# A change to a kernel

A Trainium2 kernel in raw Bass. Each change is traced through the code before it is run; then its result is given, and at the end why.

## The inputs

From the reference program:

~~~python
kernel_name = 'mk_xattn_ffn_d1_seqx_r8_581a45'
~~~

The reference program's inputs, by name, type and shape:

~~~text
x: float32 [16, 128, 256]
ctx_2048: float32 [16, 128, 256]
L0_xattn_theta_w: float32 [64, 128]
L0_xattn_theta_b: float32 [64]
L0_xattn_phi_w: float32 [64, 128]
L0_xattn_phi_b: float32 [64]
L0_xattn_g_w: float32 [64, 128]
L0_xattn_g_b: float32 [64]
L0_xattn_ln_gamma: float32 [64, 256]
L0_xattn_ln_beta: float32 [64, 256]
L0_xattn_out_w: float32 [128, 64]
L0_xattn_out_b: float32 [128]
L0_ffn_Wg: float32 [16, 256]
L0_ffn_W1: float32 [16, 176, 256]
L0_ffn_W3: float32 [16, 176, 256]
L0_ffn_W2: float32 [16, 256, 176]
L0_ffn_Ws1: float32 [352, 256]
L0_ffn_Ws3: float32 [352, 256]
L0_ffn_Ws2: float32 [256, 352]
~~~

## The kernel

This version passes the check below. Parts that the changes do not touch are left out, as marked.

~~~python
from contextlib import ExitStack
import numpy as np
import concourse.bass as bass
from concourse import mybir
ALU = mybir.AluOpType
ACT = mybir.ActivationFunctionType
AX = mybir.AxisListType
F32 = mybir.dt.float32
F16 = mybir.dt.float16
I32 = mybir.dt.int32
U32 = mybir.dt.uint32
P = 128
B = 16
T = 256
L = 64
NE = 16
# ... lines 17 to 21 left out
TOPK = 4
EPS = 1e-5
WS = 64.0
REGION = B * P + P
NT = (B * P * TOPK + NE * (P - 1)) // P + 1
NT += -NT % 8
SLOTS = NE * REGION
# ... lines 29 to 31 left out
WU = W13 + W2
ROW32 = T + 2 * NE
ROW = 2 * ROW32
TOKENS = B * P
COLS = {}
_at = 0
for _n, _w in (("ident", P), ("mean", P), ("lower", NG * NG), ("rank", TOPK * NE), ("carry", 4 * NE),
               ("base", NE), ("first", B), ("pad", 1), ("tau", 1), ("half", NE), ("gamma", 2 * L), ("beta", 2 * L), ("gb", 2 * L),
               ("thw", L), ("phw", L), ("gw", L), ("wg", 2 * NE), ("outw", P), ("thb", 1), ("phb", 1)):
    COLS[_n] = (_at, _at + _w)
    _at += _w
# ... lines 43 to 49 stand in the diff
            return stack.enter_context(nc.sbuf_tensor(name, shape, dt))
        def sem(name):
            return stack.enter_context(nc.semaphore(name))
        def span(at, n):
            return slice(at, at + n) if isinstance(at, int) else bass.ds(at, n)
        def wait(eng, s, n):
            if not isinstance(n, int) or n > 0:
                eng.wait_ge(s, n)
# ... lines 58 to 62 left out
        def c(name, rows=P):
            a, b = COLS[name]
            return par[0:rows, a:b]
        small_at = COLS["thw"][0]
        def small(name, part, rows=P):
            a, b = COLS[name]
            return small16[0:rows, part, a - small_at:b - small_at]
        x_all = sb("x_all", [P, B * T])
# ... lines 71 to 76 stand in the diff
        wst2 = sb("wst2", [FC, 2, 2 * T])
        small16 = sb("small16", [P, 2, SMALL], F16)
        xn16 = sb("xn16", [P, 2, 2, T], F16)
        ctx16 = sb("ctx16", [P, 2, 2, T], F16)
        st1 = sb("st1", [P, B, 6])
        mv1 = sb("mv1", [P, B, 2])
# ... lines 83 to 106 left out
        Q = 4
# ... lines 108 to 113 left out
        score = sb("score", [P, Q * NE])
# ... lines 115 to 123 left out
        sel = sb("sel", [P, Q * NE])
        sel16 = sb("sel16", [P, Q * NE], F16)
        cum = sb("cum", [P, Q * NE])
        base = sb("base", [P, NE])
        pad_rows = sb("pad_rows", [P, ROW32])
        slot = sb("slot", [P, Q * NE])
        onek = sb("onek", [P, Q * TOPK * NE])
        slot_f = sb("slot_f", [P, B * TOPK])
        slot_k = sb("slot_k", [P, B * TOPK], U32)
        cnt = sb("cnt", [P, NE])
        cnt_i = sb("cnt_i", [P, NE], I32)
        nt_a = sb("nt_a", [P, NE])
        nt_i = sb("nt_i", [P, NE], I32)
        nt_s = sb("nt_s", [P, NE], I32)
        nt_f = sb("nt_f", [P, NE])
        ntc = sb("ntc", [P, NE])
        ones_e = sb("ones_e", [P, NE])
        full = sb("full", [P, NE])
        before = sb("before", [P, NE])
        te = sb("te", [P, 1])
        first_t = sb("first_t", [P, 1])
# ... lines 145 to 153 stand in the diff
        hT = sb("hT", [FC, 2, 4 * P], F16)
# ... lines 155 to 174 stand in the diff
        ctx_in_s = [sem("ctx_in0"), sem("ctx_in1")]
        par_in, wst_in0, wst_in1 = sem("par_in"), sem("wst_in0"), sem("wst_in1")
        x_in = [sem(f"x_in{i}") for i in range(4)]
        wst_in = [wst_in0, wst_in1]
        names = ("stat_done aggr_done r1_eps r1_done small_hi small_lo base_set xn_ready xhi_ready xlo_ready "
                 "chi_ready clo_ready hrlo_ready xc_ready th_mm ph_mm thph_ready g_mm g_ready s_mm max_ready "
# ... lines 181 to 185 left out
                 "rank one_hot weights_set slots slots_by_rank slots_sum dest_set sel_ready pre_mm pre_read "
                 "slot_ready scattered zero_set counts_ready "
                 "table_v tab_set tab_mm table_ready tails_in out_written acc_v meta_set").split()
        S = {n: sem(n) for n in names}
        part_in = [sem(f"part_in{n}") for n in range(B // CB)]
        acc_done = sem("acc_done")
        FFN = "xt_mm xt_ready up_mm silu_ready h_ready hhi_ready hlo_ready ht_mm hT_ready dn_mm y_ready".split()
        SH = {n: sem(f"sh_{n}") for n in FFN}
        EX = {n: sem(f"ex_{n}") for n in FFN}
        LAG = {"hlo_ready": 3, "hT_ready": 3}
        RS = {n: [sem(f"ex_{n}{m}") for m in range(RING)] for n in LAG}
        def ring_count(name, t, rel=None):
            if isinstance(t, int):
                return 16 * (t // RING + 1) + (16 if t % RING >= RING - LAG[name] else 0)
            m = rel % RING
            return 4 * (t - m) + 16 + (16 if m >= RING - LAG[name] else 0)
        y_out = [sem(f"y_out{m}") for m in range(YR)]
        xt_in = [sem(f"xt_in{m}") for m in range(MR)]
        meta_in = [sem(f"meta_in{m}") for m in range(RING)]
# ... lines 205 to 211 left out
        def pipeline(eng, step, shared_step, between=None):
            between = between or (lambda stage, n: None)
            for s in range(FIRST):
                step(s, s % 4)
                between("A", s)
            with eng.Fori(FIRST, B - 3, 4) as i:
# ... lines 218 to 223 left out
        def shared_units(eng, shared_step, first, last, unroll, between):
            for b in range(first, first + unroll):
                for u in range(2):
                    shared_step(b, u, first, last)
                    between("S", 2 * b + u)
            if first + unroll < last:
                with eng.Fori(first + unroll, last) as b:
                    for u in range(2):
                        shared_step(b, u, first, last)
            for u in range(2):
                shared_step(last, u, first, last)
                between("S", 2 * last + u)
        def tile(s, v, lag, part, count=B):
            if not isinstance(s, int) or 0 <= s - lag < count:
                part(s - lag, (v - lag) % 4)
# ... lines 239 to 245 stand in the diff
                step(s, s, None)
            with eng.Fori(2 * RING, NT - BODY + 1, BODY) as i:
                for v in range(BODY):
                    if v % RING == 0:
                        r = eng.snap(4 * (i + v) + 16)
                    step(i + v, v, r)
            for s in range(NT, NT + lags):
                step(s, s % MR + MR, None)
        def load_four(eng, ap, top):
            _, values = nc.values_load_multi_w_load_instructions(
                ap, engines=(eng.engine,), min_val=0, max_val=top,
                skip_runtime_bounds_check_because="made on the chip from counts of tokens, within the bounds for any input")
            return values
        class TileValues:
            def __init__(self, eng, table, top):
                self.eng, self.table, self.top, self.of = eng, table, top, {}
            def load(self, t, at):
                self.of.update(zip(range(at, at + 4), load_four(self.eng, self.table[0:1, span(t, 4)], self.top)))
        def has(s, lag):
            return not isinstance(s, int) or 0 <= s - lag < NT
        def shared(n, lag, first, last):
            return not isinstance(n, int) or 2 * first <= n - lag < 2 * last
        U, H, Y = [TP, GP], [SP_, PT], [TS, HO]
# ... lines 269 to 272 left out
        def _(sp):
# ... lines 274 to 285 left out
            def load_weights(e, j):
                wait(sp, S["wl_ready"], e - 1)
                sp.dma_start(wst13[:, j, :], w13_in[span(e, 1), :, :].rearrange("a p f -> (a p) f")).then_inc(wst_in[j], 16)
                sp.dma_start(wst2[:, j, :], w2_in[span(e, 1), :, :].rearrange("a p f -> (a p) f")).then_inc(wst_in[j], 16)
            for e in range(2):
                load_weights(e, e)
            with sp.Fori(2, NU - 1, 2) as e:
                load_weights(e, 0)
                load_weights(e + 1, 1)
            sp.wait_ge(S["zero_set"], 1)
            sp.dma_start(scatter_rows[SLOTS:SLOTS + P, :], pad_rows[:, :]).then_inc(S["tails_in"], 16)
            sp.wait_ge(S["counts_ready"], 1)
            for e in range(0, NE, 4):
                counts = load_four(sp, cnt_i[0:1, e:e + 4], TOKENS)
                for j in range(4):
                    sp.dma_start(scatter_rows[bass.ds(counts[j] + (e + j) * REGION, P), :], pad_rows[:, :]).then_inc(S["tails_in"], 16)
            sp.wait_ge(S["tails_in"], 16 * (NE + 1))
            sp.wait_ge(S["scattered"], 16 * B * TOPK)
            sp.wait_ge(S["table_ready"], 1)
            def load_tile(t, m, r):
                if not isinstance(t, int) or t >= MR:
                    sp.wait_ge(EX["up_mm"], t - MR + 1)
                sp.dma_start_transpose(xT[:, m, :, :], scatter_rows[bass.ds(r, P), 0:T].bitcast(F16)).then_inc(xt_in[m], 16)
            for t in range(MR):
                if t % 4 == 0:
                    first = load_four(sp, row_i[:, t:t + 4], SLOTS)
                load_tile(t, t, first[t % 4])
            with sp.Fori(MR, NT - MR + 1, MR) as t:
                for m in range(MR):
                    if m % 4 == 0:
                        first = load_four(sp, row_i[:, span(t + m, 4)], SLOTS)
                    load_tile(t + m, m, first[m % 4])
            for m in range(YR):
                sp.wait_ge(y_out[m], 16 * NT // YR)
            rv = ranked[0:TOPK * TOKENS, :].rearrange("(k b p) t -> k p b t", k=TOPK, p=P)
            ov = out.rearrange("b p t -> p b t")
            for n in range(B // CB):
                for k in range(TOPK):
                    sp.dma_start(part(n, k).rearrange("p (b t) -> p b t", t=T), rv[k][:, CB * n:CB * n + CB, :]).then_inc(part_in[n], 16)
            for n in range(B // CB):
                sp.wait_ge(acc_done, n + 1)
                sp.dma_start(ov[:, CB * n:CB * n + CB, :],
                             x_all[:, CB * n * T:CB * (n + 1) * T].rearrange("p (b t) -> p b t", t=T)).then_inc(S["out_written"], 16)
            sp.wait_ge(S["out_written"], 16 * B // CB)
        @block.scalar
        def _(act):
            A = nc.scalar.activation
            act.wait_ge(par_in, 32)
            def weights_high(s, u):
                j = u % 2
                act.wait_ge(wst_in[j], 16 * s + 32 - 16 * j)
                A(w[:, span(s * WU, 2 * UP1)], wst13[:, j, :], ACT.Copy, scale=WS)
                A(w[0:FC, span(s * WU + W13, 2 * T)], wst2[:, j, :], ACT.Copy, scale=WS).then_inc(S["wh_ready"], 1)
            def theta_phi(b, u):
# ... lines 340 to 342 left out
                wait(act, S["s_mm"], b - 1)
                A(th[:, j, :], TP[0:L, 0:T], ACT.Identity, bias=c("thb", L), scale=1 / WS)
                A(ph[:, j, :], TP[0:L, T:2 * T], ACT.Identity, bias=c("phb", L), scale=1 / WS).then_inc(S["thph_ready"], 1)
            def exps(b, u):
                j = u % 2
                act.wait_ge(S["max_ready"], b + 1)
                wait(act, S["pt_mm"], b - 1)
                wait(act, S["rs_ready"], b - 1)
                for h in range(2):
                    i = A(p_sb[:, j, h * T:(h + 1) * T], SP_[:, h * T:(h + 1) * T], ACT.Exp,
                          bias=nmax[:, j, h:h + 1], accum_out=psums[:, j, h:h + 1])
                i.then_inc(S["p_ready"], 1)
            def copy_pT(b, u):
                j = u % 2
                act.wait_ge(S["pt_mm"], b + 1)
                wait(act, S["t_mm"], b - 1)
                A(pT[:, j, :], PT, ACT.Copy).then_inc(S["pt_ready"], 1)
            def relu(b, u):
                j = u % 2
                act.wait_ge(S["ht_mm"], b + 1)
                wait(act, S["o_mm"], b - 1)
                A(hr16[0:L, j, 0, :], HO[0:L, 0:T], ACT.Relu).then_inc(S["hr_ready"], 1)
            def high(b, u):
                j = u % 2
                act.wait_ge(S["xn2_ready"], b + 1)
                A(rows_all[:, span(b * ROW, T)], xn2[:, j, :], ACT.Copy).then_inc(S["hi_ready"], 1)
            def normalised_high(b, u):
                act.wait_ge(S["xn_ready"], b + 1)
                wait(act, S["g_mm"], b - 1)
                wait(act, S["ph_mm"], b - 1)
                A(xn16[:, u % 2, 0, :], xn[:, u % 2, :], ACT.Copy).then_inc(S["xhi_ready"], 1)
            def context_high(b, u):
                if isinstance(b, int) and b in (0, 4):
                    act.wait_ge(ctx_in_s[b // 4], 16)
                wait(act, S["th_mm"], b - 1)
                A(ctx16[:, u % 2, 0, :], ctx_all[:, span(b * T, T)], ACT.Copy).then_inc(S["chi_ready"], 1)
            def copy_xT(b, u):
                act.wait_ge(S["xt_mm"], b + 1)
                A(xT_all[:, span(b * 4 * P, 4 * P)], XB16, ACT.Copy).then_inc(S["xt_ready"], 1)
            def route_exp(b0):
                act.wait_ge(S["route_z"], b0 + 4)
                A(qe[:, :], qz[:, :], ACT.Exp).then_inc(S["route_e"], 4)
# ... lines 385 to 395 left out
            def gate(G, n, j):
                act.wait_ge(G["up_mm"], n + 1)
                A(silu[:, j, :], U[j][:, 0:NF], ACT.Silu, scale=1 / WS).then_inc(G["silu_ready"], 1)
            def hidden_high(G, n, j):
                act.wait_ge(G["h_ready"], n + 1)
                wait(act, G["ht_mm"], n - 1)
                A(hh[:, j, 0:NF], hid[:, j, :], ACT.Copy).then_inc(G["hhi_ready"], 1)
            def sstep(b, u, first, last):
                n = 2 * b + u
                if shared(n, 0, first, last):
                    gate(SH, n, u)
                if shared(n, 1, first, last):
                    act.wait_ge(SH["ht_mm"], n)
                    wait(act, SH["dn_mm"], n - 2)
                    A(hT[:, 1 - u, :], H16[1 - u], ACT.Copy).then_inc(SH["hT_ready"], 1)
                if shared(n, 0, first, last):
                    hidden_high(SH, n, u)
            def between(stage, n):
# ... lines 414 to 449 stand in the diff
            expert_pipeline(act, estep)
            shared_units(act, sstep, B1, B, 1, lambda stage, n: None)
        @block.tensor
        def _(pe):
            mm, tr = nc.tensor.matmul, nc.tensor.transpose
# ... lines 455 to 457 left out
            def wparts(to, name, of, rows=P):
                for n, (wpart, part) in enumerate(((0, 0), (0, 1), (1, 0))):
                    i = mm(to, small(name, wpart, rows), of[:, part, :], start=n == 0, stop=n == 2)
                return i
            def theta(b, u):
                pe.wait_ge(S["clo_ready"], b + 1)
                wait(pe, S["thph_ready"], b)
# ... lines 465 to 468 left out
            def project_g(b, u):
                pe.wait_ge(S["xlo_ready"], b + 1)
                wait(pe, S["g_ready"], b)
# ... lines 472 to 476 left out
            def scores(b, u):
                j = u % 2
                pe.wait_ge(S["thph_ready"], b + 1)
                wait(pe, S["p_ready"], b)
# ... lines 481 to 483 left out
            def transpose_p(b, u):
                j = u % 2
                pe.wait_ge(S["p_ready"], b + 1)
                wait(pe, S["pt_ready"], b)
# ... lines 488 to 491 left out
            def attend(b, u):
# ... lines 493 to 495 left out
                wait(pe, S["gmv_done"], b)
# ... lines 497 to 505 left out
            def transpose_h(b, u):
                j = u % 2
                pe.wait_ge(S["hpre_ready"], b + 1)
                wait(pe, S["xr_ready"], b)
# ... lines 510 to 517 left out
            def transpose_rows(b, u):
                pe.wait_ge(S["lo_ready"], b + 1)
                wait(pe, S["xt_ready"], b)
                for k in range(4):
                    i = tr(XB16[:, k * P:(k + 1) * P], rows_all[:, span(b * ROW + k * P, P)], ident16)
                i.then_inc(S["xt_mm"], 1)
            def router(b, u):
                pe.wait_ge(S["xt_ready"], b + 1)
                wait(pe, S["lg_ready"], b)
                if u == AFTER_COUNT % 4 and (not isinstance(b, int) or b >= AFTER_COUNT):
                    pe.wait_ge(S["pre_read"], b - AFTER_COUNT + 4)
                for k in range(4):
                    for w in range(2):
                        i = mm(LB[:, u * NE:(u + 1) * NE], xT_all[:, span((b * 4 + k) * P, P)],
# ... lines 532 to 556 left out
            def up(done, j, xt, wcol):
                for k in range(2):
                    for wpart, part in ((0, 0), (0, 1), (1, 0)):
                        i = mm(U[j][:, 0:UP1], xt(2 * part + k), w[:, span(wcol + (2 * wpart + k) * UP1, UP1)],
# ... lines 561 to 566 left out
            def down(done, j, y, wcol, start, stop):
                for k in range(2):
                    for wpart, part in ((0, 0), (0, 1), (1, 0)):
                        i = mm(y[:, 0:T], hT[:, j, (2 * part + k) * P:(2 * part + k + 1) * P],
                               w[0:FC, span(wcol + W13 + (2 * wpart + k) * T, T)],
                               start=start and k == 0 and (wpart, part) == (0, 0), stop=stop and k == 1 and wpart == 1)
                i.then_inc(done, 1)
            def sstep(b, u, first, last):
# ... lines 575 to 580 left out
                if shared(n, 0, first, last):
                    wait(pe, SH["h_ready"], n - 1)
                    up(SH["up_mm"], u, lambda k: xT_all[:, span((b * 4 + k) * P, P)], u * WU)
                if shared(n, 1, first, last):
                    pe.wait_ge(SH["hlo_ready"], n)
                    wait(pe, SH["hT_ready"], n - 2)
                    transpose_hidden(SH["ht_mm"], 1 - u)
                if shared(n, 2, first, last):
                    if u == 0:
                        wait(pe, SH["y_ready"], b - 1)
                    pe.wait_ge(SH["hT_ready"], n - 1)
                    down(SH["dn_mm"], u, Y[0], u * WU, start=u == 0, stop=u == 1)
            def transpose_table():
                pe.wait_ge(S["tab_set"], 1)
                for n in range(3):
                    i = tr(LB[0:1, 256 + n * NT:256 + (n + 1) * NT], tab[0:NT, n:n + 1], ident[0:NT, 0:NT])
# ... lines 597 to 605 left out
            pe.wait_ge(SH["y_ready"], B1)
            for name in ("xr_ready", "xt_ready", "pre_read"):
                pe.wait_ge(S[name], B)
            weights = TileValues(pe, exp_i, (NU - 1) * WU)
            def estep(s, step_v, r):
                v = step_v % RING
                k = (v + 1) % 2
                def ready(name, lag):
                    t = s - lag
                    pe.wait_ge(RS[name][(v - lag) % RING], ring_count(name, t) if r is None else r)
                if r is not None and step_v == 0 or r is None and s == NT:
                    weights.load(s - 4, step_v - 4)
                if has(s, 0) and step_v % 4 == 0:
                    weights.load(s, step_v)
                if has(s, 3):
                    ready("hlo_ready", 3)
                    transpose_hidden(EX["ht_mm"], k)
                if has(s, 1):
                    m = (step_v - 1) % MR
                    pe.wait_ge(xt_in[m], 2 * (s - 1 - m) + 16)
                    wait(pe, EX["h_ready"], s - 2)
                    up(EX["up_mm"], k, lambda q: xT[:, m, q, :], weights.of[step_v - 1])
                if has(s, 3):
                    ready("hT_ready", 3)
                    if r is None and s >= NT:
                        pe.wait_ge(EX["y_ready"], s - 4)
                    down(EX["dn_mm"], k, Y[k], weights.of[step_v - 3], start=True, stop=True)
            expert_pipeline(pe, estep)
            pe.wait_ge(EX["y_ready"], NT)
            shared_units(pe, sstep, B1, B, 1, lambda stage, n: None)
# ... lines 636 to 642 stand in the diff
                for b in range(4 * n, 4 * n + 4):
                    V.bn_stats(st1[:, b, :], x_all[:, b * T:(b + 1) * T]).then_inc(S["stat_done"], 1)
                for b in range(4 * n, 4 * n + 4):
                    dve.wait_ge(S["stat_done"], b + 1)
                    V.bn_aggr(mv1[:, b, :], st1[:, b, :]).then_inc(S["aggr_done"], 1)
            V.memset(pad_rows[:, :], 0.0).then_inc(S["meta_set"], 1)
            V.memset(hr16[L:L + 1, :, 0, :], 1.0)
            V.memset(hr16[L:L + 1, :, 1, :], 0.0)
            stats1(0)
            dve.wait_ge(par_in, 32)
            for name, lag in LAG.items():
# ... lines 654 to 660 stand in the diff
            dve.wait_ge(S["small_hi"], 1)
            V.scalar_tensor_tensor(small16[:, 1, :], small32, WS, small16[:, 0, :], ALU.mult, ALU.subtract).then_inc(S["small_lo"], 1)
            def normalise(b, u):
                j = u % 2
                if isinstance(b, int) and b in R1_WAITS:
                    dve.wait_ge(S["r1_done"], R1_WAITS[b])
                wait(dve, S["xlo_ready"], b - 1)
                V.tensor_scalar(xn[:, j, :], x_all[:, span(b * T, T)], mv1[:, span(b, 1), 0:1].rearrange("p a c -> p (a c)"),
                                r1[:, span(b, 1)], ALU.subtract, ALU.mult).then_inc(S["xn_ready"], 1)
# ... lines 670 to 672 left out
            def values(b, u):
                j = u % 2
                dve.wait_ge(S["g_mm"], b + 1)
                wait(dve, S["t_mm"], b - 1)
                V.scalar_tensor_tensor(g_sb[:, j, :], GP[:, 0:2 * L], 1 / WS, c("gb"), ALU.mult, ALU.add).then_inc(S["g_ready"], 1)
            def row_max(b, u):
                j = u % 2
                dve.wait_ge(S["s_mm"], b + 1)
                wait(dve, S["p_ready"], b - 1)
# ... lines 682 to 686 left out
            def attended(b, u):
# ... lines 688 to 690 left out
                V.tensor_tensor(tx[:, j, :].rearrange("p (h l) -> p h l", h=2), TS[:, 0:2 * L].rearrange("p (h l) -> p h l", h=2),
                                rsum[:, j, :].unsqueeze(2).broadcast_to([P, 2, L]), ALU.mult).then_inc(S["tx_ready"], 1)
# ... lines 693 to 700 left out
            def latent_moments(b, u):
                j = u % 2
                dve.wait_ge(S["ta_done"], b + 1)
                V.scalar_tensor_tensor(tmv[:, j, 1:2], tmv[:, j, 0:1], tmv[:, j, 0:1], tmv[:, j, 1:2], ALU.mult, ALU.add).then_inc(S["tmv_ready"], 1)
# ... lines 705 to 707 left out
            def latent_var(b, u):
                j = u % 2
                dve.wait_ge(S["gmv_done"], b + 1)
                wait(dve, S["trs_ready"], b - 1)
                V.scalar_tensor_tensor(vneg[:, j:j + 1], gmv[:, j, 0:1], gmv[:, j, 0:1], gmv[:, j, 1:2],
                                       ALU.mult, ALU.subtract).then_inc(S["vneg_ready"], 1)
            def latent_centre(b, u):
                j = u % 2
                V.scalar_tensor_tensor(tx[:, j, :], tx[:, j, :], gmv[:, j, 0:1], c("gamma"), ALU.subtract, ALU.mult).then_inc(S["hc_done"], 1)
            def latent_out(b, u):
# ... lines 718 to 720 left out
                wait(dve, S["ht_mm"], b - 1)
                V.scalar_tensor_tensor(hpre[:, j, :], tx[:, j, :], trs[:, j:j + 1], c("beta"), ALU.mult, ALU.add).then_inc(S["hpre_ready"], 1)
            def residual(b, u):
                dve.wait_ge(S["o_mm"], b + 1)
                dve.wait_ge(S["xc_ready"], b + 1)
                xs = x_all[:, span(b * T, T)]
                V.scalar_tensor_tensor(xs, HO[:, T:2 * T], 1 / WS, xs, ALU.mult, ALU.add).then_inc(S["xr_ready"], 1)
            def stats2(b, u):
                dve.wait_ge(S["xr_ready"], b + 1)
                own_wait(dve)
                V.bn_stats(st2[:, u % 2, :], x_all[:, span(b * T, T)]).then_inc(S["st2_done"], 1)
            def aggr2(b, u):
                dve.wait_ge(S["st2_done"], b + 1)
                wait(dve, S["r2_ready"], b - 1)
                own_wait(dve)
                V.bn_aggr(mv2[:, u % 2, :], st2[:, u % 2, :]).then_inc(S["mv2_ready"], 1)
            def normalise2(b, u):
                j = u % 2
                dve.wait_ge(S["r2_ready"], b + 1)
                wait(dve, S["lo_ready"], b - 1)
                V.tensor_scalar(xn2[:, j, :], x_all[:, span(b * T, T)], mv2[:, j, 0:1], r2[:, j:j + 1],
                                ALU.subtract, ALU.mult).then_inc(S["xn2_ready"], 1)
            def logits(b, u):
                dve.wait_ge(S["l_mm"], b + 1)
                V.tensor_scalar(lg[:, u * NE:(u + 1) * NE], LB[:, u * NE:(u + 1) * NE], 1 / WS, None, ALU.mult).then_inc(S["lg_ready"], 1)
            def weights_low(s, u):
                j = u % 2
                dve.wait_ge(S["wh_ready"], s + 1)
                V.scalar_tensor_tensor(w[:, span(s * WU + 2 * UP1, 2 * UP1)], wst13[:, j, :], WS,
                                       w[:, span(s * WU, 2 * UP1)], ALU.mult, ALU.subtract)
                V.scalar_tensor_tensor(w[0:FC, span(s * WU + W13 + 2 * T, 2 * T)], wst2[:, j, :], WS,
                                       w[0:FC, span(s * WU + W13, 2 * T)], ALU.mult, ALU.subtract).then_inc(S["wl_ready"], 1)
            def bc(a, n):
                return a.unsqueeze(2).broadcast_to([P, a.shape[1], n])
            def by_k(a):
                return rows3(a, NE).unsqueeze(2).broadcast_to([P, Q, TOPK, NE])
            def route_max(b0):
                dve.wait_ge(S["lg_ready"], b0 + 4)
                V.tensor_reduce(qm[:, :], rows3(lg, NE), AX.X, ALU.max).then_inc(S["route_max"], 4)
            def route_less_max(b0):
                dve.wait_ge(S["route_max"], b0 + 4)
                V.tensor_tensor(rows3(qz, NE), rows3(lg, NE), bc(qm[:, :], NE), ALU.subtract).then_inc(S["route_z"], 4)
            def route_sum(b0):
                dve.wait_ge(S["route_e"], b0 + 4)
                V.tensor_reduce(qs[:, :], rows3(qe, NE), AX.X, ALU.add).then_inc(S["route_sum"], 4)
# ... lines 766 to 768 left out
            def route_score(b0):
                dve.wait_ge(S["route_recip"], b0 + 4)
                V.tensor_tensor(rows3(score, NE), rows3(qe, NE), bc(qr[:, :], NE), ALU.mult).then_inc(S["route_score"], 4)
            def group_max(b0):
                dve.wait_ge(S["route_score"], b0 + 4)
                V.tensor_reduce(gmax[:, :], rows3(score, NG), AX.X, ALU.max).then_inc(S["group_max"], 4)
            def group_compare(b0):
                gm = gmax[:, :].rearrange("p (q g) -> p q g", g=NG)
                other = gm.unsqueeze(2).broadcast_to([P, Q, NG, NG])
                own = gm.unsqueeze(3).broadcast_to([P, Q, NG, NG])
# ... lines 779 to 781 left out
            def group_equal(b0):
                e3q = geq[:, :].rearrange("p (q g) -> p q g", q=Q)
                dve.wait_ge(S["group_cmp"], b0 + 4)
                V.tensor_tensor(e3q, e3q, c("lower").unsqueeze(1).broadcast_to([P, Q, NG * NG]), ALU.mult).then_inc(S["group_eq"], 4)
            def group_before(b0):
                dve.wait_ge(S["group_eq"], b0 + 4)
                V.tensor_tensor(gcmp[:, :], gcmp[:, :], geq[:, :], ALU.add).then_inc(S["group_before"], 4)
            def group_rank(b0):
                dve.wait_ge(S["group_before"], b0 + 4)
                V.tensor_reduce(grank[:, :], gcmp[:, :].rearrange("p (g h) -> p g h", h=NG), AX.X, ALU.add).then_inc(S["group_rank"], 4)
            def group_choose(b0):
                dve.wait_ge(S["group_rank"], b0 + 4)
                V.tensor_scalar(gsel[:, :], grank[:, :], float(TOPG), None, ALU.is_lt)
                V.tensor_scalar(gsub[:, :], grank[:, :], float(TOPG), -1.0, ALU.is_lt, ALU.add).then_inc(S["group_chosen"], 4)
            def mask_mult(b0):
                dve.wait_ge(S["group_chosen"], b0 + 4)
                V.tensor_tensor(rows3(masked, NG), rows3(score, NG), bc(gsel[:, :], NG), ALU.mult).then_inc(S["mask_mult"], 4)
            def mask_add(b0):
                dve.wait_ge(S["mask_mult"], b0 + 4)
                V.tensor_tensor(rows3(masked, NG), rows3(masked, NG), bc(gsub[:, :], NG), ALU.add).then_inc(S["masked"], 4)
# ... lines 802 to 807 left out
            def top_four(b0):
                dve.wait_ge(S["top_values"], b0 + 4)
                V.memset(rows3(top8, 8)[:, :, TOPK:8], -1.0).then_inc(S["top_four"], 4)
# ... lines 811 to 819 left out
            def chosen(b0):
                dve.wait_ge(S["chosen_diff"], b0 + 4)
                V.tensor_scalar(sel16[:, :], repl[:, :], 2.0, None, ALU.is_ge).then_inc(S["sel_ready"], 4)
                V.tensor_scalar(sel[:, :], repl[:, :], 2.0, None, ALU.is_ge).then_inc(S["chosen"], 4)
            def rank_scan(b0):
                dve.wait_ge(S["chosen"], b0 + 4)
                V.tensor_tensor_scan(cum[:, :], c("carry"), sel[:, :], 0.0, ALU.mult, ALU.add).then_inc(S["rank_scan"], 4)
            def rank_mask(b0):
                dve.wait_ge(S["rank_scan"], b0 + 4)
                V.tensor_tensor(cum[:, :], cum[:, :], sel[:, :], ALU.mult).then_inc(S["rank"], 4)
            def rank_one_hot(b0):
                dve.wait_ge(S["rank"], b0 + 4)
                V.tensor_tensor(onek[:, :].rearrange("p (q k e) -> p q k e", q=Q, k=TOPK), by_k(cum),
                                c("rank").rearrange("p (k e) -> p k e", k=TOPK).unsqueeze(1).broadcast_to([P, Q, TOPK, NE]),
# ... lines 834 to 843 stand in the diff
                V.tensor_tensor(rows3(slot, NE), LB[:, 64:64 + Q * NE].rearrange("p (q e) -> p q e", e=NE),
                                base[:, :].unsqueeze(1).broadcast_to([P, Q, NE]), ALU.add).then_inc(S["slots"], 4)
                dve.wait_ge(S["slots"], b0 + 4)
                V.tensor_tensor(base[:, :], base[:, :], LB[:, 128:128 + NE], ALU.add).then_inc(S["pre_read"], 4)
            def slots_by_rank(b0):
                dve.wait_ge(S["slots"], b0 + 4)
                dve.wait_ge(S["one_hot"], b0 + 4)
                V.tensor_tensor(onek[:, :].rearrange("p (q k e) -> p q k e", q=Q, k=TOPK),
                                onek[:, :].rearrange("p (q k e) -> p q k e", q=Q, k=TOPK), by_k(slot), ALU.mult).then_inc(S["slots_by_rank"], 4)
            def slots_sum(b0):
                dve.wait_ge(S["slots_by_rank"], b0 + 4)
                V.tensor_reduce(slot_f[:, span(b0 * TOPK, Q * TOPK)], onek[:, :].rearrange("p (q e) -> p q e", e=NE),
                                AX.X, ALU.add).then_inc(S["slots_sum"], 4)
            def slots_out(b0):
                dve.wait_ge(S["slots_sum"], b0 + 4)
                V.tensor_copy(slot_k[:, span(b0 * TOPK, Q * TOPK)], slot_f[:, span(b0 * TOPK, Q * TOPK)]).then_inc(S["slot_ready"], 4)
# ... lines 860 to 906 left out
            def hidden(G, n, j):
                dve.wait_ge(G["silu_ready"], n + 1)
                V.scalar_tensor_tensor(hid[:, j, :], U[j][:, NF:UP1], 1 / WS, silu[:, j, :], ALU.mult, ALU.mult).then_inc(G["h_ready"], 1)
            def hidden_low(G, n, j, done, by):
                dve.wait_ge(G["hhi_ready"], n + 1)
                V.tensor_tensor(hh[:, j, NF:2 * NF], hid[:, j, :], hh[:, j, 0:NF], ALU.subtract).then_inc(done, by)
            tv = [0]
            def link(i):
                tv[0] += 1
                i.then_inc(S["table_v"], 1)
                dve.wait_ge(S["table_v"], tv[0])
# ... lines 918 to 920 left out
            def count_tiles():
                V.memset(ones_e[:, :], 1.0)
                link(V.scalar_tensor_tensor(nt_i[:, :], base[:, :], float(P - 1), c("base"), ALU.add, ALU.subtract))
                link(V.tensor_scalar(nt_s[:, :], nt_i[:, :], P.bit_length() - 1, None, ALU.logical_shift_right))
                link(V.tensor_copy(nt_f[:, :], nt_s[:, :]))
                link(V.tensor_tensor_scan(ntc[:, :], ones_e[:, :], nt_f[:, :], 0.0, ALU.mult, ALU.add))
            def tile_expert():
                V.tensor_scalar(full[:, :], ntc[:, :], c("tau"), None, ALU.is_le)
                link(V.scalar_tensor_tensor(before[:, :], ntc[:, :], c("tau"), ntc[:, :], ALU.is_le, ALU.mult))
                V.tensor_reduce(te[:, :], full[:, :], AX.X, ALU.add)
                link(V.tensor_reduce(first_t[:, :], before[:, :], AX.X, ALU.max))
# ... lines 932 to 941 stand in the diff
            b0 = B - Q
            def between(stage, n):
                if stage == "A":
                    if n < 3:
                        stats1(n + 1)
# ... lines 947 to 987 left out
            def sstep(b, u, first, last):
                n = 2 * b + u
                if shared(n, 0, first, last):
                    hidden(SH, n, u)
                if isinstance(b, int) and first == 0:
                    between("S", n)
                if shared(n, 0, first, last):
                    hidden_low(SH, n, u, SH["hlo_ready"], 1)
                if u == 1 and shared(n, 2, first, last):
                    dve.wait_ge(SH["dn_mm"], n - 1)
                    xs = x_all[:, span((b - 1) * T, T)]
                    V.scalar_tensor_tensor(xs, Y[0][:, 0:T], 1 / WS, xs, ALU.mult, ALU.add).then_inc(SH["y_ready"], 1)
            pipeline(dve, step, sstep, lambda stage, n: stage in ("A", "R") and between(stage, n))
            def estep(s, step_v, r):
                v = step_v % RING
                k = (v + 1) % 2
                if has(s, 3):
                    dve.wait_ge(EX["ht_mm"], s - 2)
                    wait(dve, EX["dn_mm"], s - 4)
                    V.tensor_copy(hT[:, k, :], H16[k]).then_inc(RS["hT_ready"][(v - 3) % RING], 16)
                if has(s, 2):
                    hidden_low(EX, s - 2, v % 2, RS["hlo_ready"][(v - 2) % RING], 16)
                if has(s, 1):
                    hidden(EX, s - 1, k)
            expert_pipeline(dve, estep)
            def add_part(n, k):
                xs = x_all[:, CB * n * T:CB * (n + 1) * T]
                if k == 0:
                    dve.wait_ge(part_in[n], 16 * TOPK)
                else:
                    dve.wait_ge(S["acc_v"], n * (TOPK - 1) + k)
                V.scalar_tensor_tensor(xs, part(n, k), 1 / WS, xs, ALU.mult, ALU.add).then_inc(*((S["acc_v"], 1) if k < TOPK - 1 else (acc_done, 1)))
            def adds(stage, n):
                if 2 * B1 + 5 <= n < 2 * B:
                    add_part((n - 2 * B1 - 5) // TOPK, (n - 2 * B1 - 5) % TOPK)
            shared_units(dve, sstep, B1, B, B - B1, adds)
            dve.wait_ge(SH["y_ready"], B)
            for n in range(B // CB):
                for k in range(TOPK):
                    if n * TOPK + k >= 2 * (B - B1) - 5:
                        add_part(n, k)
        @block.gpsimd
        def _(pool):
            G = nc.gpsimd
            pool.wait_ge(par_in, 32)
            def rstd1(n):
                rs = r1[:, 4 * n:4 * n + 4]
                pool.wait_ge(S["aggr_done"], 4 * n + 4)
                G.tensor_scalar(rs, mv1[:, 4 * n:4 * n + 4, 1:2].rearrange("p b c -> p (b c)"), EPS, None, ALU.add).then_inc(S["r1_eps"], 1)
                pool.wait_ge(S["r1_eps"], n + 1)
                G.tensor_tensor(rs, rs, c("half")[:, 0:4], ALU.pow).then_inc(S["r1_done"], 1)
            rstd1(0)
            half = c("half")[:, 0:1]
            def add_context(b, u):
# ... lines 1042 to 1045 left out
                G.tensor_tensor(xs, xs, ctx_all[:, b * T:(b + 1) * T], ALU.add).then_inc(S["xc_ready"], 1)
            def context_low(b, u):
                pool.wait_ge(S["chi_ready"], b + 1)
                G.tensor_tensor(ctx16[:, u % 2, 1, :], ctx_all[:, b * T:(b + 1) * T], ctx16[:, u % 2, 0, :], ALU.subtract).then_inc(S["clo_ready"], 1)
            def latent_rstd(b, u):
                j = u % 2
                pool.wait_ge(S["vneg_ready"], b + 1)
                wait(pool, S["hpre_ready"], b - 1)
                G.tensor_scalar(vpos[:, j:j + 1], vneg[:, j:j + 1], -1.0, EPS, ALU.mult, ALU.add).then_inc(S["v_done"], 1)
                pool.wait_ge(S["v_done"], b + 1)
                G.tensor_tensor(trs[:, j:j + 1], vpos[:, j:j + 1], half, ALU.pow).then_inc(S["trs_ready"], 1)
            def rstd2(b, u):
                j = u % 2
                pool.wait_ge(S["mv2_ready"], b + 1)
                wait(pool, S["xn2_ready"], b - 1)
                G.tensor_scalar(v2[:, j:j + 1], mv2[:, j, 1:2], EPS, None, ALU.add).then_inc(S["v2_done"], 1)
                pool.wait_ge(S["v2_done"], b + 1)
                G.tensor_tensor(r2[:, j:j + 1], v2[:, j:j + 1], half, ALU.pow).then_inc(S["r2_ready"], 1)
            def normalised_low(b, u):
                pool.wait_ge(S["xhi_ready"], b + 1)
                G.tensor_tensor(xn16[:, u % 2, 1, :], xn[:, u % 2, :], xn16[:, u % 2, 0, :], ALU.subtract).then_inc(S["xlo_ready"], 1)
            def low(b, u):
                pool.wait_ge(S["hi_ready"], b + 1)
                G.tensor_tensor(rows_all[:, b * ROW + T:b * ROW + 2 * T], xn2[:, u % 2, :], rows_all[:, b * ROW:b * ROW + T],
                                ALU.subtract).then_inc(S["lo_ready"], 1)
            def scatter_to(k):
                def part(b, u):
                    if u == 0:
                        pool.wait_ge(S["slot_ready"], b + 4)
                        pool.wait_ge(S["weights_set"], b + 4)
                        pool.wait_ge(S["dest_set"], b + 4)
                    G.indirect_dma_start(scatter_rows, bass.IndirectOffsetOnAxis(ap=slot_k[:, b * TOPK + k:b * TOPK + k + 1], axis=0),
                                         rows32[:, b * ROW32:(b + 1) * ROW32], None).then_inc(S["scattered"], 16)
                return part
            scatter = [scatter_to(k) for k in range(TOPK)]
# ... lines 1081 to 1090 left out
                tile(s, v, 11, scatter[3])
            for s in range(B + POOL_LAG):
                step(s, s % 4)
                if 1 <= s <= 3:
                    rstd1(s)
# ... lines 1096 to 1107 stand in the diff
    tile = lambda a: np.broadcast_to(np.asarray(a, np.float32).reshape(1, -1), (P, np.asarray(a).size))
    g = np.arange(NG)
    return {
        "ident": np.eye(P, dtype=np.float32),
        "mean": np.full((P, P), 1.0 / P, np.float32),
        "lower": tile(g[None, :] < g[:, None]),
        "rank": tile(np.repeat(np.arange(1, TOPK + 1), NE)),
        "carry": tile(np.tile(np.arange(NE) > 0, 4)),
        "base": tile(np.arange(NE) * REGION),
        "first": (k[:, None] + P * np.arange(B)[None, :] - TOKENS).astype(np.float32),
        "pad": (TOPK * TOKENS + k[:, None]).astype(np.float32),
        "tau": k[:, None].astype(np.float32),
        "half": np.full((P, NE), -0.5, np.float32),
    }, np.concatenate([np.eye(P), k[:, None] < k[None, :], np.ones((P, P))], 1).astype(np.float16)
def kernel(x, ctx_2048, L0_xattn_theta_w, L0_xattn_theta_b, L0_xattn_phi_w, L0_xattn_phi_b, L0_xattn_g_w,
           L0_xattn_g_b, L0_xattn_ln_gamma, L0_xattn_ln_beta, L0_xattn_out_w, L0_xattn_out_b, L0_ffn_Wg,
           L0_ffn_W1, L0_ffn_W3, L0_ffn_W2, L0_ffn_Ws1, L0_ffn_Ws3, L0_ffn_Ws2):
    import concourse.bacc as bacc
    from concourse.bass_utils import run_bass_kernel_spmd
    f = lambda a: np.asarray(a)
    consts, halves = constants()
    def rows(a):
        full = np.zeros((P, a.shape[1]), np.float32)
# ... lines 1131 to 1133 left out
    consts.update({
        "gamma": latent(L0_xattn_ln_gamma), "beta": latent(L0_xattn_ln_beta),
        "gb": np.broadcast_to(np.tile(f(L0_xattn_g_b), 2), (P, 2 * L)),
        "thw": f(L0_xattn_theta_w).T, "phw": f(L0_xattn_phi_w).T, "gw": f(L0_xattn_g_w).T,
        "wg": f(L0_ffn_Wg).T.reshape(2, P, NE).transpose(1, 0, 2).reshape(P, 2 * NE),
        "outw": rows(np.concatenate([f(L0_xattn_out_w).T, f(L0_xattn_out_b).reshape(1, P)])),
        "thb": rows(f(L0_xattn_theta_b).reshape(L, 1)), "phb": rows(f(L0_xattn_phi_b).reshape(L, 1)),
    })
    params = np.concatenate([consts[n] for n in COLS], 1)
    assert params.shape == (P, NCOLS)
    w1 = np.concatenate([f(L0_ffn_Ws1).reshape(2, NF, T), f(L0_ffn_W1)])
    w3 = np.concatenate([f(L0_ffn_Ws3).reshape(2, NF, T), f(L0_ffn_W3)])
    w2 = np.concatenate([f(L0_ffn_Ws2).reshape(T, 2, NF).transpose(1, 0, 2), f(L0_ffn_W2)])
    w13 = np.concatenate([w1, w3], 1).transpose(0, 2, 1).reshape(NU, 2, P, UP1).transpose(0, 2, 1, 3).reshape(NU, P, 2 * UP1)
# ... lines 1148 to 1150 left out
    arrays = {n: np.ascontiguousarray(a) for n, a in arrays.items()}
    nc = bacc.Bacc("TRN2", target_bir_lowering=False, num_devices=1)
    args = [nc.dram_tensor(n, a.shape, mybir.dt.from_np(a.dtype), kind="ExternalInput").ap() for n, a in arrays.items()]
    out = nc.dram_tensor("out_dram", (B, P, T), F32, kind="ExternalOutput").ap()
# ... lines 1155 to 1157 left out
~~~

## The check

Each version is built for the chip and then run in the instruction-level simulator with its race detector on. The run must end, and the outputs must be finite and agree with the reference within bounds. A version can fail by a data race, a semaphore race, a deadlock, NaN or inf, wrong values, a read of memory that it has not written, or a refusal by the build. The simulator fills memory that was never written with NaN and refuses most reads of bytes that still belong to an earlier tile. The race detector takes semaphore waits and drains, with what follows from them, as order. Queue order serves between TensorE's matmuls and transposes, except in the row-tile case below; on another engine it does not order a compute instruction's write after an earlier compute instruction's read, whatever the distance. It also counts as data races, when nothing orders them, two engines on one PSUM bank and 32-partition quadrant, reads included; two matmuls from different row tiles of one tiling mode into one bank and quadrant; and two Pool instructions in which different Q7 cores both read or both write the same 16 partitions, the cores being counted from each operand's start partition. A wait on an engine's compute instruction covers its earlier compute instructions. Most reads of SBUF or PSUM bytes last written under another tensor's name are refused, padding included.

## Change 1, to the kernel above

~~~diff
--- before.py
+++ after.py
@@ -43,7 +43,7 @@
 NCOLS = _at
 SMALL = COLS["outw"][1] - COLS["thw"][0]
 def build(nc, x, ctx_in, params, halves, w13_in, w2_in, out):
-    scatter_rows = nc.dram_tensor("slot_rows", (SLOTS + P, ROW32), F32, kind="Internal").ap()
+    scatter_rows = nc.dram_tensor("slot_rows", (SLOTS + P + 1, ROW32), F32, kind="Internal").ap()
     ranked = nc.dram_tensor("ranked", (TOPK * TOKENS + P, T), F32, kind="Internal").ap()
     with ExitStack() as stack:
         def sb(name, shape, dt=F32):
@@ -71,6 +71,8 @@
         ctx_all = sb("ctx_all", [P, B * T])
         rows32 = sb("rows_all", [P, B * ROW32])
         rows_all = rows32[:, :].bitcast(F16)
+        def tails(of, n):
+            return of.rearrange("p (b c) -> p b c", c=ROW32)[:, :, T:ROW32].rearrange("p b (e two) -> p b e two", two=2)[:, :, :, n]
         xT_all = sb("xT_all", [P, B * 4 * P], F16)
         w = sb("w", [P, NU * WU], F16)
         wst13 = sb("wst13", [P, 2, 2 * UP1])
@@ -145,9 +147,11 @@
         used = sb("used", [P, 1])
         in_expert = sb("in_expert", [P, 1])
         in_rows = sb("in_rows", [P, 1])
+        exp_f = sb("exp_f", [P, 1])
+        pair_at = sb("pair_at", [P, 1])
         tab = sb("tab", [P, 3])
         tab_i = sb("tab_i", [1, 3 * NT], I32)
-        row_i, exp_e, exp_i = (tab_i[:, n * NT:(n + 1) * NT] for n in range(3))
+        row_i, pair_i, exp_i = (tab_i[:, n * NT:(n + 1) * NT] for n in range(3))
         silu = sb("silu", [P, 2, NF])
         hid = sb("hid", [P, 2, NF])
         hh = sb("hh", [P, 2, 2 * NF], F16)
@@ -155,20 +159,20 @@
         RING = 4
         YR = 4
         MR = 8
-        META = 2 * NE
         _at = [0]
         def reuse(n):
             _at[0] += n
             assert _at[0] <= B * T
             return ctx_all[:, _at[0] - n:_at[0]]
-        meta = reuse(MR * META)
+        meta = reuse(MR * 2)
         xT = reuse(MR * 2 * P).bitcast(F16).rearrange("p (j k t) -> p j k t", j=MR, k=4)
         y_sb = reuse(YR * T).rearrange("p (j c) -> p j c", j=YR)
         CB = 4
         def part(n, k):
             at = 2 * WU + (n * TOPK + k) * 2 * CB * T
             return w[:, at:at + 2 * CB * T].bitcast(F32)
-        idx = sb("idx", [P, YR], U32)
+        def pair(m):
+            return meta[:, 2 * m:2 * m + 1], meta[:, 2 * m + 1:2 * m + 2].bitcast(U32)
         bank = [stack.enter_context(nc.psum_tensor(f"bank{i}", [P, 512], F32)) for i in range(8)]
         TP, GP, SP_, PT, TS, HO, XB, LB = [b[:, :] for b in bank]
         XB16 = XB.bitcast(F16)[:, 0:4 * P]
@@ -239,7 +243,7 @@
         def group(s, v, lag, part):
             if (v - lag) % 4 == 0 and (not isinstance(s, int) or 0 <= s - lag < B - 4):
                 part(s - lag)
-        BODY = 6 * RING
+        BODY = MR
         assert (NT - 2 * RING) % BODY == 0 and BODY % MR == 0 and NT % MR == 0 and 2 * RING == MR
         def expert_pipeline(eng, step, lags=3):
             for s in range(2 * RING):
@@ -414,36 +418,30 @@
                 if stage == "R":
                     route_exp(B - Q)
             pipeline(act, step, sstep, between)
-            experts = TileValues(act, exp_e, NE - 1)
-            rows = TileValues(act, row_i, SLOTS)
-            def load_meta(t, step_v):
+            flat = scatter_rows.rearrange("r c -> (r c)")
+            pairs = TileValues(act, pair_i, SLOTS * ROW32 + T + 2 * NE)
+            def load_pair(step_v):
                 m = step_v % MR
-                wait(act, EX["y_ready"], t - MR + 1)
-                act.dma_start(meta[:, m * META:(m + 1) * META], scatter_rows[bass.ds(rows.of[step_v], P), T:ROW32]).then_inc(meta_in[m % RING], 16)
+                at = flat[bass.ds(pairs.of[step_v], P * ROW32)].rearrange("(p c) -> p c", c=ROW32)
+                act.dma_start(meta[:, 2 * m:2 * m + 2], at[:, 0:2]).then_inc(meta_in[m % RING], 16)
             def estep(s, step_v, r):
                 v = step_v % RING
                 k = (v + 1) % 2
-                if r is not None and step_v == 0 or r is None and s == NT:
-                    experts.load(s - 4, step_v - 4)
-                if has(s, 0) and step_v % 4 == 0:
-                    rows.load(s, step_v)
-                if has(s, 0):
-                    load_meta(s, step_v)
-                if has(s, 3) and (step_v - 3) % 4 == 0:
-                    experts.load(s - 3, step_v - 3)
                 if has(s, 1):
                     gate(EX, s - 1, k)
+                if has(s, 0) and step_v % 4 == 0:
+                    pairs.load(s, step_v)
                 if has(s, 1):
                     hidden_high(EX, s - 1, k)
                 if has(s, 3):
                     t = s - 3
-                    m, at = (step_v - 3) % YR, (step_v - 3) % MR * META
-                    e = experts.of[step_v - 3]
+                    m = (step_v - 3) % YR
                     wait(act, y_out[m], 4 * (t - m))
                     act.wait_ge(meta_in[m], 4 * (t - m) + 16)
-                    A(idx[:, m:m + 1], meta[:, span(e + (at + NE), 1)], ACT.Copy)
                     act.wait_ge(EX["dn_mm"], t + 1)
-                    A(y_sb[:, m, :], Y[k][:, 0:T], ACT.Copy, scale=meta[:, span(e + at, 1)]).then_inc(EX["y_ready"], 1)
+                    A(y_sb[:, m, :], Y[k][:, 0:T], ACT.Copy, scale=pair((step_v - 3) % MR)[0]).then_inc(EX["y_ready"], 1)
+                if has(s, 0):
+                    load_pair(step_v)
             act.wait_ge(S["tails_in"], 16 * (NE + 1))
             act.wait_ge(S["scattered"], 16 * B * TOPK)
             act.wait_ge(S["table_ready"], 1)
@@ -636,7 +634,6 @@
         @block.vector
         def _(dve):
             V = nc.vector
-            rows3d = rows32[:, :].rearrange("p (b c) -> p b c", c=ROW32)
             rows3 = lambda a, n: a[:, :].rearrange("p (q e) -> p q e", e=n)
             def stats1(n):
                 dve.wait_ge(x_in[n], 16)
@@ -654,7 +651,7 @@
                 for m in range(RING - lag, RING):
                     dve.sem_inc(RS[name][m], 16)
             dve.wait_ge(S["meta_set"], 1)
-            V.tensor_copy(pad_rows[:, T + NE:ROW32], c("pad").broadcast_to([P, NE])).then_inc(S["zero_set"], 1)
+            V.tensor_copy(tails(pad_rows[:, :].bitcast(I32), 1), c("pad").unsqueeze(2).broadcast_to([P, 1, NE])).then_inc(S["zero_set"], 1)
             small32 = par[:, small_at:small_at + SMALL]
             V.tensor_scalar(small16[:, 0, :], small32, WS, None, ALU.mult).then_inc(S["small_hi"], 1)
             V.tensor_copy(base[:, :], c("base")).then_inc(S["base_set"], 1)
@@ -834,10 +831,10 @@
                                 ALU.is_equal).then_inc(S["one_hot"], 4)
             def token_weights(b0):
                 dve.wait_ge(S["chosen"], b0 + 4)
-                V.tensor_tensor(rows3d[:, span(b0, Q), T:T + NE], rows3(score, NE), rows3(sel, NE), ALU.mult).then_inc(S["weights_set"], 4)
+                V.tensor_tensor(tails(rows32[:, :], 0)[:, span(b0, Q), :], rows3(score, NE), rows3(sel, NE), ALU.mult).then_inc(S["weights_set"], 4)
             def destinations(b0):
                 dve.wait_ge(S["rank"], b0 + 4)
-                V.scalar_tensor_tensor(rows3d[:, span(b0, Q), T + NE:T + 2 * NE], rows3(cum, NE), float(TOKENS),
+                V.scalar_tensor_tensor(tails(rows32[:, :].bitcast(I32), 1)[:, span(b0, Q), :], rows3(cum, NE), float(TOKENS),
                                        bc(c("first")[:, span(b0, Q)], NE), ALU.mult, ALU.add).then_inc(S["dest_set"], 4)
             def slots(b0):
                 dve.wait_ge(S["pre_mm"], b0 + 4)
@@ -932,10 +929,12 @@
             def tile_row():
                 V.tensor_scalar(used[:, :], te[:, :], float(NE), None, ALU.is_lt)
                 link(V.tensor_scalar(in_expert[:, :], first_t[:, :], c("tau"), -float(P), ALU.subtract, ALU.mult))
-                V.tensor_tensor(tab[:, 1:2], te[:, :], used[:, :], ALU.mult)
+                V.tensor_tensor(exp_f[:, :], te[:, :], used[:, :], ALU.mult)
                 link(V.tensor_tensor(in_rows[:, :], in_expert[:, :], used[:, :], ALU.mult))
-                V.tensor_scalar(tab[:, 2:3], tab[:, 1:2], float(WU), float(2 * WU), ALU.mult, ALU.add)
-                V.scalar_tensor_tensor(tab[:, 0:1], te[:, :], float(REGION), in_rows[:, :], ALU.mult, ALU.add).then_inc(S["tab_set"], 1)
+                V.tensor_scalar(tab[:, 2:3], exp_f[:, :], float(WU), float(2 * WU), ALU.mult, ALU.add)
+                V.tensor_scalar(pair_at[:, :], exp_f[:, :], 2.0, float(T), ALU.mult, ALU.add)
+                link(V.scalar_tensor_tensor(tab[:, 0:1], te[:, :], float(REGION), in_rows[:, :], ALU.mult, ALU.add))
+                V.scalar_tensor_tensor(tab[:, 1:2], tab[:, 0:1], float(ROW32), pair_at[:, :], ALU.mult, ALU.add).then_inc(S["tab_set"], 1)
             def tile_table():
                 dve.wait_ge(S["tab_mm"], 1)
                 V.tensor_copy(tab_i[:, :], LB[0:1, 256:256 + 3 * NT]).then_inc(S["table_ready"], 1)
@@ -1096,12 +1095,12 @@
             def place_tile(t, m):
                 pool.wait_ge(EX["y_ready"], t + 1)
                 own_wait(pool)
-                G.indirect_dma_start(ranked, bass.IndirectOffsetOnAxis(ap=idx[:, m:m + 1], axis=0),
-                                     y_sb[:, m, :], None, bounds_check=TOPK * TOKENS - 1, oob_is_err=False).then_inc(y_out[m], 16)
-            for t in range(YR):
+                G.indirect_dma_start(ranked, bass.IndirectOffsetOnAxis(ap=pair(m)[1], axis=0),
+                                     y_sb[:, m % YR, :], None, bounds_check=TOPK * TOKENS - 1, oob_is_err=False).then_inc(y_out[m % YR], 16)
+            for t in range(MR):
                 place_tile(t, t)
-            with pool.Fori(YR, NT - YR + 1, YR) as t:
-                for m in range(YR):
+            with pool.Fori(MR, NT - MR + 1, MR) as t:
+                for m in range(MR):
                     place_tile(t + m, m)
 def constants():
     k = np.arange(P)
~~~

### Trace

1. Hunks in order.
 - `scatter_rows` grows by one row.
 - `tails(of, n)` views columns T..ROW32 as 16 (weight, destination) pairs.
 - `exp_f` and `pair_at` are new, and table column 1 becomes `pair_i`.
 - `meta` shrinks to MR*2 columns of `ctx_all`, `idx` goes, and `pair(m)` is new; `xT` and `y_sb` move down.
 - `BODY` goes from 24 to 8.
 - The ACT expert step loads two words per row, without the wait on `EX["y_ready"]`.
 - DVE writes pads, weights and destinations through `tails`, the integers as I32.
 - `tile_row` computes the pair address.
 - Pool places tiles in groups of 8, with `pair(m)[1]` as index.

2. DRAM bounds. REGION = 2048+128 = 2176, SLOTS = 34816, ROW32 = 288. The declared top is 34816*288 + 256 + 32 = 10,027,296. Adding P*ROW32 = 36,864 gives 10,064,160, which equals (34816+129)*288. The extra row is exactly what the slice needs. The extra row is never read, because `at[:, 0:2]` takes two words at the front of each stride and a real address lies at column 256 or later of a row up to SLOTS. Bounds hold.

3. Address arithmetic. An unused tile has te = 16, `used` = 0, `exp_f` = 0, row = SLOTS, address SLOTS*288+256, which is a pad row. A used tile gets row*288 + 256 + 2e. All are below 2^24, so fp32 holds them exactly. `exp_f` precedes the linked `in_rows`, whose wait covers it; `pair_at` precedes the linked `tab[:, 0:1]`. The last instruction, which raises `tab_set`, follows both, and its wait covers column 2. The table passes through an fp32 PE transpose and a copy to I32, exact for integers of this size.

4. `BODY` = 8. NT = (8192+2032)//128+1 = 80, already a multiple of 8, and (80-8)%8 = 0. The loop starts at 8, 16, ..., 72; the last body covers 72 to 79. PE at v=0 loads weight keys -4..-1 and uses -1 and -3; v=4 loads 4..7; the tail at s=80 loads keys 4..7 and uses 7 and 5. `r` is snapped at v=0 and v=4 as 4*(i+v)+16. These agree.

5. Is a meta slot overwritten too early, now that the `y_ready` wait is gone? At step s the load writes slot s%8, last held by tile s-8. At step s-1 ACT ran `wait(act, y_out[m], 4*(t - m))` with t = s-4. For s=8: t=4, m=0, `y_out[0]` >= 16, so tile 0 is placed. For s=40: t=36, m=0, 144 = 9 tiles (0, 4, ..., 32), so tile 32 is placed. For s=79: t=75, m=3, 288 = 18 tiles, the last being 71. A placed tile means its scatter has read the index, and Pool issued it only after `y_ready` passed that tile, so the activation that read the weight had finished. The removed wait is covered.

6. `meta_in[m]` shared by t and t+4: the wait for t stands in step t+3 and the load of t+4 is issued in step t+4, later on the same queue. Each wait asks 4*(t-m)+16, the full count, so no other increment meets it.

7. Pool reads `pair(m)[1]` after `y_ready` >= t+1. ACT raised that after waiting on `meta_in`, so the DMA's data has landed. `y_sb[:, m % YR, :]` and `y_out[m % YR]` match ACT's slots; trips 8..72 cover all 80 tiles, 20 per slot, as SP's 16*NT//YR = 320 needs. Pool finishes its last placements before SP's final wait.

8. Moved space: `meta` 16 columns, then `xT` starting at byte 64, a multiple of the 32 bytes a DMA transpose needs on the Trainium skill's DMA page. Earlier users of `ctx_all` are behind `scattered` and `tails_in` as before. The reused part of `ctx_all` shrinks.

9. Operand shapes. `tails(pad_rows I32, 1)` is [P,1,16] and the source `c("pad").unsqueeze(2)` broadcasts to the same. Weights and destinations are [P,4,16] on both sides, step 2 in the output, in SBUF. The zeroing memset runs before, with `meta_set` waited, so pad weights remain 0. `zero_set` gates SP.

10. What bits do the destinations hold? The write is `cum * TOKENS + first` as I32, where `"first"` is k + 128*b - 2048. For a chosen expert with rank 1, this is k + 128*b, at least 0. For an unchosen expert, `rank_mask` makes `cum` 0, so the result is k + 128*b - 2048, from -2048 to -1. Before the change this was a finite float, -2048.0. Now it is an integer pattern: -2048 is 0xFFFFF800 and -1 is 0xFFFFFFFF.

11. Who sees those bits, and under which dtype? The scatter passes `rows32[:, b * ROW32:(b + 1) * ROW32]`, an F32 view, to `scatter_rows`, declared F32. 0xFFFFF800 has sign 1, exponent all ones and a nonzero mantissa: an fp32 NaN. Every token has 12 unchosen experts, so each scattered row carries 12 NaN words, in all 64 scatters. The f16 halves in the rest of the row cannot give this, since an fp32 exponent of all ones needs a non-finite upper half.

12. Do they reach an output? ACT loads only the pair of the tile's own expert, whose destination is nonnegative, and pad rows hold 8192+k, a subnormal pattern. The index is used only as U32, and 8192 and up is dropped by `bounds_check`. So outputs would be correct if the copies are taken as bytes. The check, however, counts NaN on the way too, and these scatters move NaN as F32 from the first b0 on.

13. Weighing. Bounds, slot reuse, semaphore counts and the table all close. The riskiest new ordering, the dropped `y_ready` wait, is closed by `wait(act, y_out[m], 4 * (t - m))`. The one place left open is the negative I32 destination moved through an F32 `indirect_dma_start`; it arises for any input, on every schedule, before the expert stage. The forecast is a NaN met on the way, with a pass as the alternative if the scatter is judged only by its bytes.

Verdict before the run: it produces NaN or inf (chance of passing: 46 in 100).

### Result

The version produced NaN or inf.

~~~text
NonfiniteError: rows_all has 1536 nan elements, 4.166666666666666%
~~~

## Trying a fix

Steps 10 and 11 found it: the I32 destinations of unchosen experts are negative, hence NaN in the F32 scatter of `rows_all`. Twelve words on 128 partitions are the message's 1536, and 4.1667% makes the operand 128 x 288. Every destination must be nonnegative.

~~~diff
--- before.py
+++ after.py
@@ -835,5 +835,5 @@
             def destinations(b0):
                 dve.wait_ge(S["rank"], b0 + 4)
-                V.scalar_tensor_tensor(tails(rows32[:, :].bitcast(I32), 1)[:, span(b0, Q), :], rows3(cum, NE), float(TOKENS),
+                V.scalar_tensor_tensor(tails(rows32[:, :].bitcast(I32), 1)[:, span(b0, Q), :], rows3(cum, NE), -float(TOKENS),
                                        bc(c("first")[:, span(b0, Q)], NE), ALU.mult, ALU.add).then_inc(S["dest_set"], 4)
             def slots(b0):
@@ -1114,5 +1114,5 @@
         "carry": tile(np.tile(np.arange(NE) > 0, 4)),
         "base": tile(np.arange(NE) * REGION),
-        "first": (k[:, None] + P * np.arange(B)[None, :] - TOKENS).astype(np.float32),
+        "first": (k[:, None] + P * np.arange(B)[None, :] + TOPK * TOKENS).astype(np.float32),
         "pad": (TOPK * TOKENS + k[:, None]).astype(np.float32),
         "tau": k[:, None].astype(np.float32),
~~~

Ranks 1 to 4 now give planes 3 to 0, each still written once per token, and `add_part` sums all four. Unchosen experts get 8192 to 10239: finite fp32 patterns, never loaded. The sum's order changes only rounding. A left-out use of `first` is unlikely; the larger risk is a race that the early NaN hid, perhaps in the reused meta slots. A pass is expected. Chance of passing: 80 in 100.

The patched version passed the check.

The run confirms that the negative patterns were the fault and shows no second one; the patched version was not run on a chip. The patch cures it: NaN patterns are no longer formed, no order is added and the packed pairs stay. Rank planes and their summing order are reversed. "Every destination must be nonnegative" is too strict: an unused one need only avoid NaN and infinity patterns. That `first` has no left-out use was a guess.

## Why change 1 failed

What decides is the fp32 reading of a stored integer: exponent bits all ones with a nonzero mantissa make a NaN, and small negative integers have such patterns. They come from `- TOKENS` in `"first"`, which stays uncancelled where `cum` is 0. Before the change the same negative values were stored as floats, which are finite.

By the printed lines only the checker objects, so the patch mends what the check refuses, not an output that a chip would be expected to get wrong. The Trainium skill's DMA page makes an ordinary copy a memcpy, and F32 to F32 is no cast. The expert stage uses only the tile's own, nonnegative entry.

The trace in hindsight. The forecast was right, and steps 10 and 11 decided it. The result settles the doubt left by steps 12 and 13: a scatter that only moves bytes is still judged by its F32 view. The pass of the patched version bears out step 13 in placing the fault in the destinations alone. Step 8 takes "byte 64" from the start of `ctx_all`, whose own address is not printed. In step 7, trips 8..72 cover only tiles 8 to 79; the first eight are placed before the loop, which makes the 80.

To carry over. When integers are stored as I32 inside a buffer that a later DMA reads as F32, work out the bit pattern of every value, unused entries included: a small negative integer is an fp32 NaN, and this check refuses it even where a copy would only move bytes.
